# Rework of the middle node-tile pipeline between the second and third edge passes: bias addition, transposes, PSUM bank use and accumulator clearing

A Trainium2 kernel in raw Bass, reviewed for correctness before it was run.

## The reference

~~~python
import numpy as np
import jax
import jax.numpy as jnp
def _softmax(x, axis=-1):
    return jax.nn.softmax(x, axis=axis)
def _gelu(x):
    return jax.nn.gelu(x, approximate=True)
def _silu(x):
    return jax.nn.silu(x)
def _sigmoid(x):
    return jax.nn.sigmoid(x)
def _layernorm(x, axis=-1, eps=1e-05):
    m = jnp.mean(x, axis=axis, keepdims=True)
    v = jnp.var(x, axis=axis, keepdims=True)
    return (x - m) / jnp.sqrt(v + eps)
def _scatter_add(tgt, idx, src, axis=0):
    return tgt.at[idx].add(src)
def _segment_sum(src, seg, n):
    return jax.ops.segment_sum(src, seg, n)
kernel_name = 'mk_gnn_preln_d1_gnn_r16_1d33c8'
def setup_inputs(seed: int=0):
    np.random.seed(seed)
    _w = jnp.asarray
    def _rec_inputs():
        import jax
        import jax.numpy as jnp
        _gk = jax.random.key(seed)
        x = -4.079e-06 + 0.02 * jax.random.normal(jax.random.fold_in(_gk, 1), (6250, 128), jnp.float32)
        _s = jax.random.randint(jax.random.fold_in(_gk, 2), (50000,), 0, 6250, jnp.int32)
        _d = jax.random.randint(jax.random.fold_in(_gk, 3), (50000,), 0, 6250, jnp.int32)
        _loop = jnp.arange(6250, dtype=jnp.int32)
        src = jnp.concatenate([_s, _d, _loop])
        dst = jnp.concatenate([_d, _s, _loop])
        _o = jnp.argsort(dst, stable=True)
        src = src[_o]
        dst = dst[_o]
        return (x, src, dst)
    x, src, dst = _rec_inputs()
    def _L0_gnn_setup():
        import jax, jax.numpy as jnp
        import numpy as np
        N_NODES = 3125
        D = 128
        N_EDGES = 50000
        def _gcn_conv(x, src, dst, ew, W, b, n):
            h = x @ W
            loop = jnp.arange(n)
            s = jnp.concatenate([src, loop])
            d = jnp.concatenate([dst, loop])
            w = jnp.concatenate([ew, jnp.ones((n,), x.dtype)])
            deg = jax.ops.segment_sum(w, d, num_segments=n)
            dinv = jnp.where(deg > 0, jax.lax.rsqrt(deg), 0.0)
            norm = dinv[s] * w * dinv[d]
            out = jax.ops.segment_sum(h[s] * norm[:, None], d, num_segments=n)
            return out + b
        def _edge_encoder(x, src, dst, We, be):
            H = x.shape[-1]
            logits = x[src] @ We[:H] + x[dst] @ We[H:] + be
            return jax.nn.sigmoid(logits[:, 0])
        def _node_encoder(x, src, dst, ev, Wn, bn, n):
            agg = jax.ops.segment_sum(ev[:, None] * x[src], dst, num_segments=n)
            return jax.nn.relu(agg @ Wn + bn)
        key = jax.random.key(seed)
        ks = jax.random.split(key, 8)
        emb = jax.random.normal(ks[0], (N_NODES, D), jnp.float32) * 0.02
        emb = emb.at[0].set(0.0)
        edge_index = jax.random.randint(ks[1], (2, N_EDGES), 0, N_NODES, dtype=jnp.int64)
        W1 = jax.random.normal(ks[2], (D, 2 * D), jnp.float32) / np.sqrt(D)
        b1 = jnp.zeros((2 * D,), jnp.float32)
        We1 = jax.random.normal(ks[3], (4 * D, 1), jnp.float32) / np.sqrt(4 * D)
        be1 = jnp.zeros((1,), jnp.float32)
        Wn1 = jax.random.normal(ks[4], (2 * D, 2 * D), jnp.float32) / np.sqrt(2 * D)
        bn1 = jnp.zeros((2 * D,), jnp.float32)
        We2 = jax.random.normal(ks[5], (4 * D, 1), jnp.float32) / np.sqrt(4 * D)
        be2 = jnp.zeros((1,), jnp.float32)
        W2 = jax.random.normal(ks[6], (2 * D, D), jnp.float32) / np.sqrt(2 * D)
        b2 = jnp.zeros((D,), jnp.float32)
        return {'embedding': emb, 'edge_index': edge_index, 'W1': W1, 'b1': b1, 'We1': We1, 'be1': be1, 'Wn1': Wn1, 'bn1': bn1, 'We2': We2, 'be2': be2, 'W2': W2, 'b2': b2}
    _L0_gnn_all = _L0_gnn_setup()
    _L0_gnn_in = {k: v for k, v in _L0_gnn_all.items() if k in ('W1', 'b1', 'We1', 'be1', 'Wn1', 'bn1', 'We2', 'be2', 'W2', 'b2')}
    del _L0_gnn_all
    return {'x': x, 'src': src, 'dst': dst, 'L0_gnn_W1': _L0_gnn_in['W1'], 'L0_gnn_b1': _L0_gnn_in['b1'], 'L0_gnn_We1': _L0_gnn_in['We1'], 'L0_gnn_be1': _L0_gnn_in['be1'], 'L0_gnn_Wn1': _L0_gnn_in['Wn1'], 'L0_gnn_bn1': _L0_gnn_in['bn1'], 'L0_gnn_We2': _L0_gnn_in['We2'], 'L0_gnn_be2': _L0_gnn_in['be2'], 'L0_gnn_W2': _L0_gnn_in['W2'], 'L0_gnn_b2': _L0_gnn_in['b2']}
def reference(x, src, dst, L0_gnn_W1, L0_gnn_b1, L0_gnn_We1, L0_gnn_be1, L0_gnn_Wn1, L0_gnn_bn1, L0_gnn_We2, L0_gnn_be2, L0_gnn_W2, L0_gnn_b2):
    import jax
    import jax.numpy as jnp
    def _L0_gnn_ref(embedding, edge_index, W1, b1, We1, be1, Wn1, bn1, We2, be2, W2, b2):
        import jax, jax.numpy as jnp
        import numpy as np
        N_NODES = 3125
        D = 128
        N_EDGES = 50000
        def _gcn_conv(x, src, dst, ew, W, b, n):
            h = x @ W
            loop = jnp.arange(n)
            s = jnp.concatenate([src, loop])
            d = jnp.concatenate([dst, loop])
            w = jnp.concatenate([ew, jnp.ones((n,), x.dtype)])
            deg = jax.ops.segment_sum(w, d, num_segments=n)
            dinv = jnp.where(deg > 0, jax.lax.rsqrt(deg), 0.0)
            norm = dinv[s] * w * dinv[d]
            out = jax.ops.segment_sum(h[s] * norm[:, None], d, num_segments=n)
            return out + b
        def _edge_encoder(x, src, dst, We, be):
            H = x.shape[-1]
            logits = x[src] @ We[:H] + x[dst] @ We[H:] + be
            return jax.nn.sigmoid(logits[:, 0])
        def _node_encoder(x, src, dst, ev, Wn, bn, n):
            agg = jax.ops.segment_sum(ev[:, None] * x[src], dst, num_segments=n)
            return jax.nn.relu(agg @ Wn + bn)
        n = embedding.shape[0]
        src, dst = (edge_index[0], edge_index[1])
        ones_e = jnp.ones((src.shape[0],), embedding.dtype)
        h = _gcn_conv(embedding, src, dst, ones_e, W1, b1, n)
        nrm = jnp.sqrt(jnp.sum(h * h, axis=-1, keepdims=True))
        h = h / jnp.maximum(nrm, 1e-12)
        ev = _edge_encoder(h, src, dst, We1, be1)
        na = _node_encoder(h, src, dst, ev, Wn1, bn1, n)
        ev2 = _edge_encoder(na, src, dst, We2, be2)
        g = _node_encoder(na, src, dst, ev2, Wn1, bn1, n)
        out = _gcn_conv(g, src, dst, ev2, W2, b2, n)
        return out
    edge_index = jnp.stack([src, dst])
    h = jnp.maximum(_layernorm(x, axis=-1), 0.0)
    x = x + _L0_gnn_ref(h, edge_index, L0_gnn_W1, L0_gnn_b1, L0_gnn_We1, L0_gnn_be1, L0_gnn_Wn1, L0_gnn_bn1, L0_gnn_We2, L0_gnn_be2, L0_gnn_W2, L0_gnn_b2)
    return x
_drawn_inputs = setup_inputs
def setup_inputs(seed=0):
    import zlib
    import numpy as np
    out = dict(_drawn_inputs(seed))
    spreads = {'L0_gnn_b1': (0.0, 0.1), 'L0_gnn_bn1': (0.0, 0.1), 'L0_gnn_b2': (0.0, 0.1)}
    factors = {'L0_gnn_We1': 5.77}
    for name, (base, spread) in spreads.items():
        noise = np.random.default_rng([zlib.crc32(name.encode()), seed]).standard_normal(out[name].shape)
        drawn = base * np.exp(spread * noise) if base else spread * noise
        out[name] = jnp.asarray(drawn.astype(out[name].dtype))
    for name, factor in factors.items():
        out[name] = (out[name] * factor).astype(out[name].dtype)
    return out
~~~

## The kernel before

This version passed the check below.

Parts that the change does not touch are left out, as marked.

~~~python
from contextlib import ExitStack
import concourse.bass as bass
from concourse import mybir
PART = 128
NODES, FEAT = 6250, 128
HID = 2 * FEAT
EDGES = 106250
NODE_TILES = -(-NODES // PART)
LAST_ROWS = NODES - (NODE_TILES - 1) * PART
NODES_PAD = NODE_TILES * PART
EDGE_TILES = -(-EDGES // PART)
UNROLL = 16
LAG = 6
BLOCKS = -(-(EDGE_TILES - 1 + NODE_TILES) // PART)
TABLE = BLOCKS * PART
SPARE = NODE_TILES
PAD_DST = SPARE * PART
GROUP = 7
NODE_TURNS = NODE_TILES // GROUP
SHIFT = PART.bit_length() - 1
W_RING = 6
BANKS = 8
G_RING = 8
FIRST_AHEAD = 8
N_RING = 4
SOURCE, ONE = HID, HID + 1
ROW = HID + 2
ROW1 = FEAT + 2
WIDTH = (FEAT, FEAT + 1, ROW, FEAT)
SOURCES = (None, FEAT + 1, SOURCE)
TAB1_ACT = 2
PIECES = [(GROUP * i, GROUP) for i in range(NODE_TURNS - 1)] + [(NODE_TILES - GROUP, 4), (NODE_TILES - 3, 3)]
GATE_ROUNDS = -(-NODE_TILES // 4)
FIN_ACT = 4
HALF = 416
HALF_EACH = 4
HALF_PART = HALF // HALF_EACH
NUMBER = 1023
HALF_PAIRS = HALF + NODE_TILES - 1
LOW_TILES = 24
GROUPS, GROUP_TILES = 5, 5
DENSE_TILES = GROUPS * GROUP_TILES
EXTRA = 84
EXTRA_PAIRS = EXTRA + GROUP_TILES - 1
PASS_TILES = (HALF + EXTRA, HALF, HALF + EXTRA, HALF)
PASS_PAIRS = (HALF_PAIRS + EXTRA_PAIRS, HALF_PAIRS, HALF_PAIRS + EXTRA_PAIRS, HALF_PAIRS)
PASS_GROUPS = (GROUPS - 1, GROUPS, GROUPS - 1, GROUPS)
PASS_STEPS = [n * NODE_TILES for n in PASS_GROUPS]
ALL_PAIRS = -(-max(PASS_PAIRS) // UNROLL) * UNROLL
ALL_ENTRIES = -(-max(PASS_TILES) // UNROLL) * UNROLL
FIRST_TILES = PASS_GROUPS[0] * GROUP_TILES
BLOCK = GROUP_TILES * PART
CHUNK = 7
CHUNKS = sum(PASS_STEPS[1:]) // CHUNK
WINDOW = 8
WINDOWS = DENSE_TILES * PART // WINDOW
CELLS = WINDOW * NODE_TILES
APART = CELLS + WINDOW
SLOTS = HALF + WINDOWS
SLOT_PART = SLOTS // 2
SLOT_COLS = -(-SLOTS // PART)
QUAD = 4
PAIR_QUADS, SLOT_QUADS = PASS_PAIRS[0] // QUAD, SLOTS // QUAD
REGIONS, REGION = 5, 512
FIRST_BANKS = BANKS - REGIONS - 1
C_RING, LM_RING, S_RING = 3, 3, 3
C_TILE = NODE_TILES * PART
FLUSH = PART // WINDOW
FLUSHES = SLOTS // FLUSH
PIECE = 7
PIECES_EACH = NODE_TILES // PIECE
WIDE_RING, C_IN = 3, 2
SURE = HALF // FLUSH
PAIRS_FROM, PAIRS_EARLY = 2 * FLUSH, 320
DENSE_FROM = FLUSH * (SURE + GROUP_TILES + 2) + 10
PIECE_LAG, PIECE_SPLIT = 4, 4
LAST_SLOT = DENSE_FROM + FLUSH * (FIRST_TILES - 1) + 2 * PIECES_EACH + PIECE_LAG
TURNS = LAST_SLOT // QUAD + 1
DENSE_BANKS = GROUP_TILES
NARROW = (1, 3)
GATE_BANKS, GATE_TILES = 3, 4
NARROW_BANK = (0, 0, 0, 1, 1)
SHIFT_TILES, SHIFT_EVERY = 2, 4
CENTRED_FIRST = NODE_TILES // 2
SHIFTS = -(-NODE_TILES // SHIFT_TILES)
PAIR_BANKS = BANKS - DENSE_BANKS
LEAD = PAIR_BANKS - 1
GATE_LEAD = W_RING - 1
ADDED = [sum(PASS_PAIRS[:k]) + GROUP_TILES * sum(PASS_GROUPS[:k]) for k in (1, 2, 3, 4)]
FAR = 5000.0
# ... lines 91 to 105 left out
LN_EPS, NORM_EPS = 1e-05, 1e-12
def gnn_kernel(nc, x, src, dst, W1, b1, We1, be1, Wn1, bn1, We2, be2, W2, b2,
               ident_in, iota_in, last_row_in, node_no_in, pair_no_in, tile_no_in, slot_no_in, half_no_in, extra_no_in, out):
    fp32, bf16, f16, i32, u32, u16 = mybir.dt.float32, mybir.dt.bfloat16, mybir.dt.float16, mybir.dt.int32, mybir.dt.uint32, mybir.dt.uint16
    ALU = mybir.AluOpType
    ACT = mybir.ActivationFunctionType
    AX = mybir.AxisListType
    VEC, SCA, TEN, SYN, POO = (mybir.EngineType.DVE, mybir.EngineType.Activation, mybir.EngineType.PE, mybir.EngineType.SP,
                               mybir.EngineType.Pool)
    ctx = ExitStack()
    with ctx:
        def sb(name, shape, dt=fp32):
            return ctx.enter_context(nc.sbuf_tensor(name, shape, dt))
        def sem(name):
            return ctx.enter_context(nc.semaphore(name))
        row_floats = (FEAT, ROW1, ROW, FEAT)
        tables = [nc.dram_tensor(f"table{k + 1}", [NODES_PAD, w], fp32).ap() for k, w in enumerate(row_floats)]
        dst_s, src_s, dst_mid, src_mid = (nc.dram_tensor(n, [TABLE, PART], i32).ap() for n in ("dst_s", "src_s", "dst_mid", "src_mid"))
        counts = nc.dram_tensor("counts", [1 + DENSE_TILES, PART, C_TILE], u16).ap()
# ... lines 125 to 175 left out
        mean = sb("mean", [PART, NODE_TILES])
        dinv = roots[:, 1, :]
        dinv2 = sb("dinv2", [PART, NODE_TILES])
        att = sb("att", [PART, NODE_TILES, 2])
        norm_sq = sb("norm_sq", [PART, NODE_TILES])
        rnorm = sb("rnorm", [PART, NODE_TILES])
        row_scale = sb("row_scale", [PART, NODE_TILES])
        gate_dst = sb("gate_dst", [PART, NODE_TILES])
        carrier = sb("carrier", [PART, 1])
        credit = sb("credit", [PART, 10])
        rows = sb("rows", [PART, UNROLL, ROW])
        weights = sb("weights", [PART, 2 * QUAD, PART])
        gates = step1[:, 0:G_RING * PART].rearrange("p (u f) -> p u f", f=PART)
        def within(whole, at, shape, dt=fp32):
            size = 1
            for n in shape:
                size *= n
            words = size if dt in (fp32, i32) else size // 2
            part = whole[:, at:at + words]
            part = part if dt == fp32 else part.bitcast(dt)
            names = "abc"[:len(shape)]
            return part.rearrange(f"p ({' '.join(names)}) -> p {' '.join(names)}", **dict(zip(names, shape))) if len(shape) > 1 else part
        spare_rows = tab_area[:, :]
        in_half_tile = within(spare_rows[0:HALF_PART, :], 0, [HALF_EACH, HALF_PAIRS])
        half_src = within(spare_rows[0:HALF_PART, :], HALF_EACH * HALF_PAIRS, [HALF_EACH, PART], i32)
# ... lines 201 to 280 left out
        ps_high = ctx.enter_context(nc.psum_tensor("ps_high", [PART, REGIONS * REGION], fp32))
        ps = [ctx.enter_context(nc.psum_tensor(f"ps{i}", [PART, REGION], fp32)) for i in range(BANKS - REGIONS)] + [
# ... lines 283 to 302 left out
        centred, squared = sem("centred"), sem("squared")
        tab_ready, tab_stored = [sem(f"tab_ready{k}") for k in range(2)], [sem(f"tab_stored{k}") for k in range(4)]
        w1T_sent, w1T_ready, b1_rep_ready, w_prod, w_prod_ready = (
            sem(n) for n in ("w1T_sent", "w1T_ready", "b1_rep_ready", "w_prod", "w_prod_ready"))
        slots_free = sem("slots_free")
        landed = [sem(f"landed{u}") for u in range(UNROLL)]
        tiles_landed, pairs_done = ([sem(f"{n}{k}") for k in range(4)] for n in ("tiles_landed", "pairs_done"))
        weights_ready, gates_ready = sem("weights_ready"), sem("gates_ready")
        pairs_added = sem("pairs_added")
        odd_staged, even_staged = sem("odd_staged"), sem("even_staged")
        tiles_staged, tiles_sent, tiles_turned, tiles_done, tiles_read = (
            sem(n) for n in ("tiles_staged", "tiles_sent", "tiles_turned", "tiles_done", "tiles_read"))
        diag_ready, sums_turned, na_sent = (sem(n) for n in ("diag_ready", "sums_turned", "na_sent"))
        h_squared, normed, scale_chain, scale_ready, scaled, pool_scaled = (
            sem(n) for n in ("h_squared", "normed", "scale_chain", "scale_ready", "scaled", "pool_scaled"))
        acc_cleared, acc2_cleared = sem("acc_cleared"), sem("acc2_cleared")
        gate_rows_sent, gate_even_moved, gate_odd_moved = sem("gate_rows_sent"), sem("gate_even_moved"), sem("gate_odd_moved")
        scale1_ready, tab1_by_act = sem("scale1_ready"), sem("tab1_by_act")
        half_ready, low_sent, ld_half, ld_half_gather, ld_slots = (sem(n) for n in ("half_ready", "low_sent", "ld_half", "ld_half_gather", "ld_slots"))
        keys_ready, in_tile_ready, lo_ready, cols_sent, cols_taken = (
            sem(n) for n in ("keys_ready", "in_tile_ready", "lo_ready", "cols_sent", "cols_taken"))
        half_tile_ready, half_cols_sent, half_taken, tables_ready, half_rows_ready = (
            sem(n) for n in ("half_tile_ready", "half_cols_sent", "half_taken", "tables_ready", "half_rows_ready"))
        hots_ready, cells_cleared, cells_done, cells_copied, flushed = (
            sem(n) for n in ("hots_ready", "cells_cleared", "cells_done", "cells_copied", "flushed"))
# ... lines 328 to 350 left out
        def quad_loader(engine, *parts):
            loaded = []
            def load(end):
                while len(loaded) * QUAD < min(end, PASS_PAIRS[0]):
                    at = slice(len(loaded) * QUAD, (len(loaded) + 1) * QUAD)
# ... lines 356 to 509 left out
        def _(pool):
            nc.gpsimd.memset(xbuf[:, NODE_TILES - 1, :], 0.0).then_inc(pads_ready, 1)
            nc.gpsimd.memset(credit[:, 2:3], 0.0).then_inc(tiles_sent, GROUP)
            nc.gpsimd.memset(credit[:, 3:4], 0.0).then_inc(tiles_done, GROUP)
            nc.gpsimd.memset(credit[:, 4:5], 0.0).then_inc(tiles_read, GROUP)
            nc.gpsimd.memset(credit[:, 5:6], 0.0).then_inc(h_squared, GROUP)
            nc.gpsimd.memset(credit[:, 6:7], 0.0).then_inc(coarse_ready, GROUP)
            nc.gpsimd.memset(credit[:, 7:8], 0.0).then_inc(lb_idx_ready, 2)
            nc.gpsimd.memset(xbuf[:, SPARE, :], 0.0).then_inc(acc_cleared, 1)
            nc.gpsimd.memset(no_cells[:, :], 0.0).then_inc(acc_cleared, 1)
            nc.gpsimd.memset(minus[:, 0, :], -float(APART)).then_inc(acc_cleared, 1)
            nc.gpsimd.memset(minus[:, 1, :], -float(PART)).then_inc(acc_cleared, 1)
            pool.wait_ge(unsorted_ready, 1)
            with pool.If(load_unsorted(POO) > 0):
                for r, (_, _, dst_out, src_out) in enumerate(sort_rounds):
                    with pool.Fori(0, EDGE_TILES) as i:
                        pool.wait_ge(sort_pos_ready, i + (EDGE_TILES * r + 1))
                        pool.sem_inc(sort_walked, 1)
                        for c, to in enumerate((dst_out, src_out)):
                            nc.gpsimd.indirect_dma_start(to.rearrange("t e -> (t e)").unsqueeze(1), bass.IndirectOffsetOnAxis(ap=sort_pos[:, :], axis=0),
                                                         sort_key[:, c:c + 1], None).then_inc(sort_placed, 16)
            pool.wait_ge(edges_copied, 32)
            def gather_bounds(k, h):
                pool.wait_ge(lb_idx_ready, k + 3)
                pool.sem_inc(lb_begun, 1)
                for u in range(GROUP):
# ... lines 536 to 541 left out
            def gather_pass(k):
                pool.wait_ge(tab_stored[k], 16 * (NODE_TURNS if k == 0 else len(PIECES)))
                for t in range(PASS_TILES[k]):
                    ahead = min(UNROLL, FIRST_AHEAD + t // 4)
                    if t >= ahead:
                        pool.wait_ge(slots_free, tiles_before(k) + t - ahead + LAG + 1)
                    nc.gpsimd.indirect_dma_start(rows[:, t % UNROLL, 0:row_floats[k]], None, tables[k],
                                                 bass.IndirectOffsetOnAxis(ap=edge_src[:, t:t + 1], axis=0)).then_inc(landed[t % UNROLL], 16)
            def stage_turn(phase, acc, cols, i):
                for u in range(GROUP):
                    pool.wait_ge(tiles_sent, tile_count(phase, i, u) + 1)
                    nc.gpsimd.tensor_copy(staged[:, u, 0:cols].unsqueeze(1),
                                          acc[:, bass.ds(i * GROUP + u, 1), 0:cols]).then_inc(tiles_staged, 1)
            def scale_rows(i):
                t = bass.ds(i * GROUP, GROUP)
                pool.wait_ge(scale_ready, i + 1)
                nc.gpsimd.tensor_tensor(tabg[:, t, 0:FEAT], xbuf[:, t, :],
                                        row_scale[:, t].unsqueeze(2).to_broadcast([PART, GROUP, FEAT]), ALU.mult).then_inc(pool_scaled, 1)
            pool.wait_ge(setup_moved, 2)
            gather_pass(0)
            pool.wait_ge(pairs_added, ADDED[0])
            def clear_turn(i):
                nc.gpsimd.tensor_copy(accg[:, bass.ds(i * GROUP, GROUP), :],
                                      ident[:, PART:PART + 1].unsqueeze(2).to_broadcast([PART, GROUP, ROW1])).then_inc(acc2_cleared, 1)
            with pool.Fori(0, 2) as i:
                stage_turn(0, xbuf, FEAT, i)
                clear_turn(i)
            with pool.Fori(0, NODE_TURNS - 2) as i:
                stage_turn(0, xbuf, FEAT, i + 2)
                scale_rows(i)
                clear_turn(i + 2)
            scale_rows(NODE_TURNS - 2)
            nc.gpsimd.memset(accg[:, SPARE, :], 0.0).then_inc(acc2_cleared, 1)
            gather_pass(1)
            gather_pass(2)
            pool.wait_ge(pairs_added, ADDED[2])
            with pool.Fori(0, NODE_TURNS) as i:
                for u in range(1, GROUP, 2):
                    pool.wait_ge(tiles_sent, tile_count(2, i, u) + 1)
                    nc.gpsimd.tensor_copy(staged[:, u, :].unsqueeze(1), acc3[:, bass.ds(i * GROUP + u, 1), 0:HID]).then_inc(odd_staged, 1)
            gather_pass(3)
        @block.scalar
        def _(act):
            act.dma_start(order[:, 1, :], by_partition(1)).then_inc(ld_order, 16)
            act.dma_start(node_no[:, :], node_no_in).then_inc(ld_nodes, 16)
            act.dma_start(pair_no[:, :], pair_no_in).then_inc(ld_const, 16)
            act.dma_start(ident[:, 0:PART], ident_in).then_inc(ld_const, 16)
            act.dma_start(iota[:, :], iota_in).then_inc(ld_const, 16)
            act.dma_start(last_row[:, :], last_row_in).then_inc(ld_const, 16)
# ... lines 591 to 594 left out
            for h in range(2):
                act.activation(first_bc[:, h * (TABLE // 2):(h + 1) * (TABLE // 2)], ps[h][:, 0:TABLE // 2], ACT.Copy).then_inc(first_moved, 1)
            act.wait_ge(first_moved, 2)
            act.wait_ge(ld_nodes, 16)
# ... lines 599 to 605 left out
            with act.Fori(0, NODE_TURNS // 2) as i:
                sign_sums(i * 2 + 1, 1)
                sign_sums(i * 2 + 2, 0)
            act.dma_start(w1e[:, 0:HID], W1).then_inc(ld_w, 16)
            act.dma_start(wn1e[:, :, 0:HID], Wn1.rearrange("(c p) n -> p c n", p=PART)).then_inc(ld_w, 16)
            with nc.allow_non_contiguous_dma("columns of weights and biases"):
                for part, (a, b) in enumerate(((0, HID), (HID, 2 * HID))):
                    act.dma_start(we1[:, :, part], We1[a:b, 0].rearrange("(c p) -> p c", p=PART)).then_inc(ld_w, 16)
                    act.dma_start(wn1e[:, :, HID + part], We2[a:b, 0].rearrange("(c p) -> p c", p=PART)).then_inc(ld_w, 16)
                act.dma_start(b1_col[:, :], b1.rearrange("(c p) -> p c", p=PART)).then_inc(ld_w, 16)
                act.dma_start(bn1_col[:, :], bn1.rearrange("(c p) -> p c", p=PART)).then_inc(ld_w, 16)
            act.dma_start(b1e_bc[:, 0:HID], b1.partition_broadcast(PART)).then_inc(ld_w, 16)
            act.dma_start(w2[:, :, :], W2.rearrange("(c p) n -> p c n", p=PART)).then_inc(ld_w, 16)
            act.dma_start(b2_bc[:, :], b2.partition_broadcast(PART)).then_inc(ld_w, 16)
# ... lines 620 to 622 left out
            act.activation(edge_src[:, 0:HALF].rearrange("p (q k) -> p k q", k=HALF_EACH), ps[4][:, 0:HALF].rearrange("p (k q) -> p k q", k=HALF_EACH),
                           ACT.Copy).then_inc(setup_moved, 1)
            act.activation(edge_src[:, HALF:], ps[4][:, HALF:HALF + EXTRA], ACT.Copy).then_inc(setup_moved, 1)
            def square_inputs(begin, end):
                for j in range(begin, end):
                    act.activation(squares[:, j, :], xn[:, j, :], ACT.Square, accum_out=stat[:, 0, j:j + 1]).then_inc(squared, 1)
# ... lines 629 to 632 left out
            act.wait_ge(w1T_sent, 1)
            act.activation(w1T[:, :, :], ps[4][:, 0:HID].rearrange("p (c n) -> p c n", c=2), ACT.Copy).then_inc(w1T_ready, 1)
            for c in range(2):
                act.activation(b1_rep[:, c, :], ones[:, :], ACT.Copy, scale=b1_col[:, c:c + 1]).then_inc(b1_rep_ready, 1)
            act.wait_ge(centred, 2)
            square_inputs(CENTRED_FIRST, NODE_TILES)
# ... lines 639 to 771 left out
            def half_pass(k):
                low = load_half(SCA, 2, LOW_TILES)
                known = {}
                def gate(m):
# ... lines 776 to 781 left out
                    if m >= W_RING:
                        ins._wait_ge(pairs_done[k], m - W_RING + 2)
                    ins.then_inc(gates_ready, 1)
                def gate_block(it):
# ... lines 786 to 802 left out
                if k == 3:
                    act.wait_ge(tiles_read, GROUP + 3 * NODE_TILES)
                for it in range(2):
                    gate_block(it)
# ... lines 807 to 809 left out
                for it in range(PASS_STEPS[k]):
                    if k < 3:
                        for m in range(pairs_before(k, it), pairs_before(k, it + 1)):
                            if m + GATE_LEAD < PASS_PAIRS[k]:
                                gate(m + GATE_LEAD)
                    n = steps_before(k) + it
                    if n % CHUNK == 0 and n > 0 and n // CHUNK + 1 < CHUNKS:
                        load_counts(n // CHUNK + 1)
                    if it + 2 < PASS_STEPS[k]:
                        gate_block(it + 2)
            def turn_sums(j):
                act.wait_ge(tiles_sent, NODE_TILES + GROUP + j + 1)
                act.activation(staged[:, j % 3, 0:PART], ps[j % 2][:, 0:PART], ACT.Copy).then_inc(sums_turned, 1)
            def rectify_sums():
                for j in range(2):
                    turn_sums(j)
                for j in range(NODE_TILES):
                    act.wait_ge(na_sent, j + 1)
                    act.wait_ge(tiles_done, NODE_TILES + j + 1)
                    for c in range(2):
                        ins = act.activation(turned_sb[:, j % GROUP, c, :], ps[2 + j % 2][:, c * PART:(c + 1) * PART],
                                             ACT.Relu, bias=bn1_col[:, c:c + 1])
                    ins.then_inc(tiles_turned, 1)
                    if j + 2 < NODE_TILES:
                        turn_sums(j + 2)
            def rectify(phase):
                with act.Fori(0, NODE_TURNS) as i:
                    for u in range(GROUP):
                        act.wait_ge(tiles_sent, tile_count(phase, i, u) + (GROUP + 1))
                        act.wait_ge(tiles_done, tile_count(phase, i, u) + 1)
                        for c in range(2):
                            ins = act.activation(turned_sb[:, u, c, :], ps[4 + u % N_RING][:, c * PART:(c + 1) * PART],
                                                 ACT.Relu, bias=bn1_col[:, c:c + 1])
                        ins.then_inc(tiles_turned, 1)
            act.wait_ge(tiles_staged, NODE_TILES)
            act.wait_ge(flushed, 16 * FLUSHES)
            for c in range(2):
# ... lines 847 to 857 left out
            for j in range(GROUP * (NODE_TURNS - FIN_ACT), NODE_TILES):
                act.activation(acc4[:, j, :], acc4[:, j, :], ACT.Copy, scale=dinv2[:, j:j + 1]).then_inc(fin_scaled, 1)
        @block.tensor
        def _(pe):
            pe.wait_ge(const_ready, 1)
            pe.wait_ge(disorder_ready, 1)
            nc.tensor.matmul(ps[5][0:1, 0:1], disorder, ones[:, 0:1], start=True, stop=True).then_inc(disorder_sent, 1)
            pe.wait_ge(unsorted_ready, 1)
            with pe.If(load_unsorted(TEN) > 0):
                for r in range(2):
                    with pe.Fori(0, EDGE_TILES) as i:
                        pe.wait_ge(sort_hot_ready, i + (2 * EDGE_TILES * r + 1))
                        nc.tensor.matmul(ps[6][:, 0:PART], ones[:, :], sort_hot, start=True, stop=True).then_inc(sort_sent, 1)
                    pe.wait_ge(sort_based, 2 * r + 1)
                    nc.tensor.matmul(ps[7][:, 0:PART], sort_hot, sort_tri, start=True, stop=True).then_inc(sort_based, 1)
                    with pe.Fori(0, EDGE_TILES) as i:
                        pe.wait_ge(sort_hot_ready, i + (2 * EDGE_TILES * r + EDGE_TILES + 1))
                        nc.tensor.matmul(ps[6][:, 0:PART], ones[:, :], sort_hot, start=True, stop=True)
                        nc.tensor.matmul(ps[7][:, 0:PART], sort_tri, sort_hot, start=True, stop=True).then_inc(sort_sent, 1)
            pe.wait_ge(first_ready, 1)
            for h in range(2):
                last = nc.tensor.matmul(ps[h][:, 0:TABLE // 2], ones[0:1, :], first[0][:, h * (TABLE // 2):(h + 1) * (TABLE // 2)], start=True, stop=True)
            last.then_inc(first_sent, 1)
            pe.wait_ge(extra_at_ready, 1)
            nc.tensor.matmul(ps[6][:, 0:2], ones[0:1, :], half_f[0:1, 1:3], start=True, stop=True).then_inc(low_sent, 1)
            pe.wait_ge(ld_const, 64)
            pe.wait_ge(src_ready, 1)
            for k in range(HALF_EACH):
                last = nc.tensor.transpose(ps[4][:, k * HALF_PART:(k + 1) * HALF_PART], half_src_f[:, k, :], ident[0:HALF_PART, 0:HALF_PART])
            last.then_inc(setup_block, 1)
            pe.wait_ge(acc_cleared, 4)
            pe.wait_ge(ld_slots, 48)
            pe.wait_ge(first_moved, 2)
            pe.wait_ge(extra_tile_ready, 1)
            nc.tensor.transpose(ps[4][:, HALF:HALF + EXTRA], extra_src_f, ident[0:EXTRA, 0:EXTRA]).then_inc(setup_block, 1)
            at = slice(SLOT_PART, SLOT_PART + EXTRA_PAIRS)
            nc.tensor.matmul(ps[0][:, at], extra_key, in_extra, start=True, stop=False, skip_group_check=True)
# ... lines 895 to 1012 left out
            def half_pass(k):
                table = (None, tabg, tab2, tab4)[k]
                known = {}
                def multiply(m):
# ... lines 1017 to 1022 left out
                    nc.tensor.matmul(ps[DENSE_BANKS + m % PAIR_BANKS][:, 0:WIDTH[k]], weights[:, m % W_RING, :],
                                     rows[:, bass.ds(known["slots"][m % UNROLL], 1), 0:WIDTH[k]].rearrange("p o f -> p (o f)"),
                                     start=True, stop=True)._wait_ge(weights_ready, weights_before(k) + m + 1).then_inc(pairs_done[k], 1)
                def multiply_block(it):
                    n, g, h = steps_before(k) + it, it // NODE_TILES, it % NODE_TILES
# ... lines 1028 to 1040 left out
            def broadcast_gates(phase):
                for t in range(GATE_ROUNDS):
# ... lines 1043 to 1048 left out
                    last.then_inc(gate_rows_sent, 1)
            def node_tiles(phase, turn, product):
                def tile(i, u, last=False):
                    if u < GROUP - 1:
                        turn(i, u + 1, tile_count(phase, i, u + 1))
# ... lines 1054 to 1060 left out
                for u in range(GROUP):
                    tile(NODE_TURNS - 1, u, last=u == GROUP - 1)
            def turn1(i, u, m):
                pe.wait_ge(tiles_staged, m + 1)
                pe.wait_ge(tiles_read, m + (GROUP + 1 - bank_gap(u)))
                nc.tensor.transpose(ps[u % N_RING][:, ROW:ROW + PART], staged[:, u, 0:FEAT], ident[:, 0:PART]).then_inc(tiles_sent, 1)
            def product1(i, u, m):
                pe.wait_ge(tiles_turned, m + 1)
                nc.tensor.matmul(ps[u % N_RING][:, 0:ROW], turned_sb[:, u, 0, :], w1e[:, :], start=True, stop=True, skip_group_check=True).then_inc(tiles_done, 1)
            def middle_tiles():
                pe.wait_ge(pairs_added, ADDED[1])
                def turn(j):
                    if j >= 2:
                        pe.wait_ge(sums_turned, j - 1)
                    nc.tensor.transpose(ps[j % 2][:, 0:PART], accg[:, j, 0:FEAT], ident[:, 0:PART]).then_inc(tiles_sent, 1)
                def sums_product(j):
                    pe.wait_ge(sums_turned, j + 1)
                    pe.wait_ge(diag_ready, j + 1)
                    if j >= 2:
                        pe.wait_ge(tiles_turned, NODE_TILES + j - 1)
                    for c in range(2):
                        at = slice(c * PART, (c + 1) * PART)
                        nc.tensor.matmul(ps[2 + j % 2][:, at], w1n[:, at], staged[:, j % 3, 0:PART], start=True, stop=False, skip_group_check=True)
                        last = nc.tensor.matmul(ps[2 + j % 2][:, at], b1n_bc[:, at], weights[:, j % W_RING, :], start=False, stop=True, skip_group_check=True)
                    last.then_inc(na_sent, 1)
                def product(j):
                    pe.wait_ge(tiles_turned, NODE_TILES + j + 1)
                    if j >= N_RING:
                        pe.wait_ge(tiles_read, GROUP + NODE_TILES + j - N_RING + 1)
                    for c in range(2):
                        last = nc.tensor.matmul(ps[4 + j % N_RING][:, 0:ROW], turned_sb[:, j % GROUP, c, :], wn1e[:, c, :], start=(c == 0), stop=(c == 1))
                    last.then_inc(tiles_done, 1)
                turn(0)
                turn(1)
                sums_product(0)
                for j in range(NODE_TILES):
                    if j + 2 < NODE_TILES:
                        turn(j + 2)
                    if j + 1 < NODE_TILES:
                        sums_product(j + 1)
                    product(j)
            def turn3(i, u, m):
                if u % 2:
                    pe.wait_ge(odd_staged, i * (GROUP // 2) + (u // 2 + 1))
                else:
                    pe.wait_ge(even_staged, i * (GROUP - GROUP // 2) + (u // 2 + 1))
                transpose2(u)
            def transpose2(u):
                for c in range(2):
                    last = nc.tensor.transpose(ps[4 + u % N_RING][:, c * PART:(c + 1) * PART], staged[:, u, c * PART:(c + 1) * PART], ident[:, 0:PART])
                last.then_inc(tiles_sent, 1)
            def product2(right):
                def product(i, u, m):
                    pe.wait_ge(tiles_turned, m + 1)
                    pe.wait_ge(tiles_read, m + (GROUP + 1 - bank_gap(u)))
                    n = right.shape[2]
                    for c in range(2):
# ... lines 1118 to 1127 left out
            middle_tiles()
            pe.wait_ge(tiles_read, GROUP + 2 * NODE_TILES)
            broadcast_gates(1)
            half_pass(2)
# ... lines 1132 to 1134 left out
        def _(v):
# ... lines 1136 to 1147 left out
            v.wait_ge(disorder_sent, 1)
            nc.vector.tensor_single_scalar(unsorted[:, :], ps[5][0:1, 0:1], 1.0, ALU.min).then_inc(unsorted_ready, 1)
            v.wait_ge(unsorted_ready, 1)
            with v.If(load_unsorted(VEC) > 0):
                v.wait_ge(ld_const, 64)
                nc.vector.tensor_scalar(sort_tri, iota[:, :], pair_no[:, 0:1], None, ALU.is_gt).then_inc(sort_added, 1)
                for r in range(2):
                    counting, placing = 2, 5
                    round_steps = 3 + EDGE_TILES * (counting + placing)
                    def digits(loaded, step):
# ... lines 1158 to 1161 left out
                        v.wait_ge(sort_step, step + 2)
                        nc.vector.tensor_scalar(sort_hot, iota[:, :], sort_digit_f, None, ALU.is_equal).then_inc(sort_hot_ready, 1)
                    def add_counts(tiles):
                        v.wait_ge(sort_sent, tiles)
# ... lines 1166 to 1443 left out
            def half_pass(k, acc):
# ... lines 1445 to 1506 left out
                v.wait_ge(pairs_added, ADDED[k])
            def spread_gates(phase):
                for t in range(1, GATE_ROUNDS, 2):
                    v.wait_ge(gate_rows_sent, GATE_ROUNDS * phase + t + 1)
# ... lines 1511 to 1513 left out
            def hidden(i, u):
# ... lines 1515 to 1518 left out
                nc.vector.scalar_tensor_tensor(hbuf[:, u, :], ps[u % N_RING][:, 0:ROW], scale, b1e_bc[:, :],
                                               ALU.mult, ALU.add).then_inc(tiles_read, 1)
            def scales(i, step):
                t = bass.ds(i * GROUP, GROUP)
                if step == 0:
                    v.wait_ge(normed, i + 1)
                    nc.vector.tensor_single_scalar(rnorm[:, t], rnorm[:, t], NORM_EPS, ALU.max).then_inc(scale_chain, 1)
                elif step == 1:
                    v.wait_ge(scale_chain, i * 4 + 1)
# ... lines 1528 to 1535 left out
                else:
                    v.wait_ge(scale_chain, i * 4 + 4)
                    nc.vector.tensor_scalar(gate_dst[:, t], gate_dst[:, t], be[:, 0:1], None, ALU.add).then_inc(scaled, 1)
            for u in range(GROUP):
                hidden(0, u)
# ... lines 1541 to 1545 left out
            for step in range(4):
                scales(NODE_TURNS - 1, step)
            v.wait_ge(scale_ready, NODE_TURNS)
            for lo, n in PIECES[NODE_TURNS - 1:]:
                nc.vector.tensor_tensor(tabg[:, lo:lo + n, 0:FEAT], xbuf[:, lo:lo + n, :],
                                        row_scale[:, lo:lo + n].unsqueeze(2).to_broadcast([PART, n, FEAT]), ALU.mult).then_inc(tab_ready[1], 1)
            v.wait_ge(scaled, NODE_TURNS)
            v.wait_ge(pool_scaled, NODE_TURNS - 1)
            v.wait_ge(tab_ready[1], len(PIECES) - NODE_TURNS + 1)
            spread_gates(0)
            v.wait_ge(acc2_cleared, NODE_TURNS + 1)
            half_pass(1, accg)
            def diagonal(j):
                if j >= W_RING:
                    v.wait_ge(na_sent, j - W_RING + 1)
                nc.vector.tensor_scalar(weights[:, j % W_RING, :], ident[:, 0:PART], accg[:, j, FEAT:FEAT + 1], None, ALU.mult).then_inc(diag_ready, 1)
            diag_lead = W_RING // 2
            for j in range(diag_lead):
                diagonal(j)
            v.wait_ge(tab_stored[1], 16 * len(PIECES))
            nc.vector.memset(tab3[:, :, ONE:ONE + 1], 1.0)
            def last_reader(i):
                end = GROUP * ROW * (i + 1) - 1
                return max((end - at_accg) // ROW1, 2 * i + 1)
            for j in range(NODE_TILES):
                if j + diag_lead < NODE_TILES:
                    diagonal(j + diag_lead)
                v.wait_ge(tiles_done, j + (NODE_TILES + GROUP + 1))
                nc.vector.tensor_scalar(gate_dst[:, j:j + 1], ps[4 + j % N_RING][:, HID + 1:ROW], be[:, 1:2], None, ALU.add)
                nc.vector.tensor_copy(tab3[:, j, 0:HID + 1], ps[4 + j % N_RING][:, 0:HID + 1]).then_inc(tiles_read, 1)
                for i in range(NODE_TURNS):
                    if last_reader(i) == j:
                        nc.vector.tensor_copy(acc3[:, GROUP * i:GROUP * (i + 1), :],
                                              ident[:, PART:PART + 1].unsqueeze(2).to_broadcast([PART, GROUP, ROW])).then_inc(acc_cleared, 1)
            v.wait_ge(acc_cleared, 4 + NODE_TURNS)
            spread_gates(1)
            half_pass(2, acc3)
            def stage_even(i, u):
                v.wait_ge(tiles_sent, tile_count(2, i, u) + 1)
                nc.vector.tensor_copy(staged[:, u, :].unsqueeze(1), acc3[:, bass.ds(i * GROUP + u, 1), 0:HID]).then_inc(even_staged, 1)
            ahead = 4
            for u in range(0, ahead, 2):
                stage_even(0, u)
            nc.vector.tensor_single_scalar(stat[:, 0, :], acc3[:, 0:NODE_TILES, ONE], 1.0, ALU.add).then_inc(sqrt_need, 1)
            rooted(2)
            chain(nc.vector.reciprocal(dinv2[:, :], dinv2[:, :]))
            def scale4(i, u):
                j = i * GROUP + u
                v.wait_ge(tiles_done, j + (2 * NODE_TILES + GROUP + 1))
                nc.vector.tensor_scalar(tab4[:, bass.ds(j, 1), :].rearrange("p o f -> p (o f)"), ps[u % N_RING][:, 0:FEAT],
                                        dinv2[:, bass.ds(j, 1)], None, ALU.mult).then_inc(tiles_read, 1)
            with v.Fori(0, NODE_TURNS - 1) as i:
                for u in range(GROUP):
# ... lines 1599 to 1616 left out
def kernel(x, src, dst, L0_gnn_W1, L0_gnn_b1, L0_gnn_We1, L0_gnn_be1, L0_gnn_Wn1, L0_gnn_bn1,
# ... lines 1618 to 1637 left out
    arrays = {
# ... lines 1639 to 1642 left out
        "iota": np.tile(np.arange(PART, dtype=np.float32), (PART, 1)),
# ... lines 1644 to 1647 left out
        "slot_no": np.tile(np.arange(SLOTS, dtype=np.float32), (PART, 1)),
# ... lines 1649 to 1653 left out
    for name, a in arrays.items():
        a = np.ascontiguousarray(a)
        given[f"in_{name}"] = a
        args.append(nc.dram_tensor(f"in_{name}", a.shape, mb.dt.from_np(a.dtype), kind="ExternalInput").ap())
    result = nc.dram_tensor("out_nodes", (NODES, FEAT), mb.dt.float32, kind="ExternalOutput").ap()
# ... lines 1659 to 1661 left out
~~~

## The change

The middle stage used to add the gated bias on the tensor engine, through a diagonal matrix and one extra matmul per half. It now multiplies the turned sums by `w1n` in one matmul, adds `b1n_bc` times the gate sum on the vector engine with one `scalar_tensor_tensor`, and transposes the result back for the ReLU. The stages are software-pipelined over banks 1 to 3, with bank 0 left to the first transpose. Clearing `acc3` moves from the vector engine to the otherwise idle GpSimd, and the vector engine spreads the second set of gates before it waits for the clears.

~~~diff
--- before.py
+++ after.py
@@ -184,8 +184,9 @@
         carrier = sb("carrier", [PART, 1])
         credit = sb("credit", [PART, 10])
         rows = sb("rows", [PART, UNROLL, ROW])
         weights = sb("weights", [PART, 2 * QUAD, PART])
+        biased_sums = weights[:, :, :].rearrange("p (s c) f -> p s (c f)", c=2)
         gates = step1[:, 0:G_RING * PART].rearrange("p (u f) -> p u f", f=PART)
         def within(whole, at, shape, dt=fp32):
             size = 1
             for n in shape:
@@ -311,9 +312,9 @@
         pairs_added = sem("pairs_added")
         odd_staged, even_staged = sem("odd_staged"), sem("even_staged")
         tiles_staged, tiles_sent, tiles_turned, tiles_done, tiles_read = (
             sem(n) for n in ("tiles_staged", "tiles_sent", "tiles_turned", "tiles_done", "tiles_read"))
-        diag_ready, sums_turned, na_sent = (sem(n) for n in ("diag_ready", "sums_turned", "na_sent"))
+        biased, biased_turned, sums_turned, na_sent = (sem(n) for n in ("biased", "biased_turned", "sums_turned", "na_sent"))
         h_squared, normed, scale_chain, scale_ready, scaled, pool_scaled = (
             sem(n) for n in ("h_squared", "normed", "scale_chain", "scale_ready", "scaled", "pool_scaled"))
         acc_cleared, acc2_cleared = sem("acc_cleared"), sem("acc2_cleared")
         gate_rows_sent, gate_even_moved, gate_odd_moved = sem("gate_rows_sent"), sem("gate_even_moved"), sem("gate_odd_moved")
@@ -572,8 +573,15 @@
                 clear_turn(i + 2)
             scale_rows(NODE_TURNS - 2)
             nc.gpsimd.memset(accg[:, SPARE, :], 0.0).then_inc(acc2_cleared, 1)
             gather_pass(1)
+            def last_reader(i):
+                end = GROUP * ROW * (i + 1) - 1
+                return max((end - at_accg) // ROW1, 2 * i + 1)
+            for i in range(NODE_TURNS):
+                pool.wait_ge(tiles_read, GROUP + NODE_TILES + min(last_reader(i), NODE_TILES - 1) + 1)
+                nc.gpsimd.tensor_copy(acc3[:, GROUP * i:GROUP * (i + 1), :],
+                                      ident[:, PART:PART + 1].unsqueeze(2).to_broadcast([PART, GROUP, ROW])).then_inc(acc_cleared, 1)
             gather_pass(2)
             pool.wait_ge(pairs_added, ADDED[2])
             with pool.Fori(0, NODE_TURNS) as i:
                 for u in range(1, GROUP, 2):
@@ -818,21 +826,28 @@
                     if it + 2 < PASS_STEPS[k]:
                         gate_block(it + 2)
             def turn_sums(j):
                 act.wait_ge(tiles_sent, NODE_TILES + GROUP + j + 1)
-                act.activation(staged[:, j % 3, 0:PART], ps[j % 2][:, 0:PART], ACT.Copy).then_inc(sums_turned, 1)
+                if j >= 3:
+                    act.wait_ge(na_sent, j - 2)
+                act.activation(staged[:, j % 3, 0:PART], ps[0][:, 0:PART], ACT.Copy).then_inc(sums_turned, 1)
             def rectify_sums():
-                for j in range(2):
-                    turn_sums(j)
-                for j in range(NODE_TILES):
-                    act.wait_ge(na_sent, j + 1)
+                def rectify_turned(j):
+                    act.wait_ge(biased_turned, j + 1)
                     act.wait_ge(tiles_done, NODE_TILES + j + 1)
                     for c in range(2):
-                        ins = act.activation(turned_sb[:, j % GROUP, c, :], ps[2 + j % 2][:, c * PART:(c + 1) * PART],
+                        ins = act.activation(turned_sb[:, j % GROUP, c, :], ps[1 + j % 3][:, HID + c * PART:HID + (c + 1) * PART],
                                              ACT.Relu, bias=bn1_col[:, c:c + 1])
                     ins.then_inc(tiles_turned, 1)
+                for j in range(4):
+                    turn_sums(j)
+                for j in range(2):
+                    rectify_turned(j)
+                for j in range(NODE_TILES):
+                    if j + 4 < NODE_TILES:
+                        turn_sums(j + 4)
                     if j + 2 < NODE_TILES:
-                        turn_sums(j + 2)
+                        rectify_turned(j + 2)
             def rectify(phase):
                 with act.Fori(0, NODE_TURNS) as i:
                     for u in range(GROUP):
                         act.wait_ge(tiles_sent, tile_count(phase, i, u) + (GROUP + 1))
@@ -1069,36 +1084,41 @@
                 nc.tensor.matmul(ps[u % N_RING][:, 0:ROW], turned_sb[:, u, 0, :], w1e[:, :], start=True, stop=True, skip_group_check=True).then_inc(tiles_done, 1)
             def middle_tiles():
                 pe.wait_ge(pairs_added, ADDED[1])
                 def turn(j):
-                    if j >= 2:
-                        pe.wait_ge(sums_turned, j - 1)
-                    nc.tensor.transpose(ps[j % 2][:, 0:PART], accg[:, j, 0:FEAT], ident[:, 0:PART]).then_inc(tiles_sent, 1)
+                    if j >= 1:
+                        pe.wait_ge(sums_turned, j)
+                    nc.tensor.transpose(ps[0][:, 0:PART], accg[:, j, 0:FEAT], ident[:, 0:PART]).then_inc(tiles_sent, 1)
                 def sums_product(j):
                     pe.wait_ge(sums_turned, j + 1)
-                    pe.wait_ge(diag_ready, j + 1)
-                    if j >= 2:
-                        pe.wait_ge(tiles_turned, NODE_TILES + j - 1)
+                    if j >= 3:
+                        pe.wait_ge(tiles_turned, NODE_TILES + j - 2)
+                    nc.tensor.matmul(ps[1 + j % 3][:, 0:HID], staged[:, j % 3, 0:PART], w1n[:, :], start=True, stop=True).then_inc(na_sent, 1)
+                def turn_biased(j):
+                    pe.wait_ge(biased, j + 1)
                     for c in range(2):
-                        at = slice(c * PART, (c + 1) * PART)
-                        nc.tensor.matmul(ps[2 + j % 2][:, at], w1n[:, at], staged[:, j % 3, 0:PART], start=True, stop=False, skip_group_check=True)
-                        last = nc.tensor.matmul(ps[2 + j % 2][:, at], b1n_bc[:, at], weights[:, j % W_RING, :], start=False, stop=True, skip_group_check=True)
-                    last.then_inc(na_sent, 1)
+                        last = nc.tensor.transpose(ps[1 + j % 3][:, HID + c * PART:HID + (c + 1) * PART], biased_sums[:, j % 4, c * PART:(c + 1) * PART], ident[:, 0:PART])
+                    last.then_inc(biased_turned, 1)
                 def product(j):
                     pe.wait_ge(tiles_turned, NODE_TILES + j + 1)
                     if j >= N_RING:
                         pe.wait_ge(tiles_read, GROUP + NODE_TILES + j - N_RING + 1)
                     for c in range(2):
                         last = nc.tensor.matmul(ps[4 + j % N_RING][:, 0:ROW], turned_sb[:, j % GROUP, c, :], wn1e[:, c, :], start=(c == 0), stop=(c == 1))
                     last.then_inc(tiles_done, 1)
                 turn(0)
-                turn(1)
-                sums_product(0)
+                for j in range(3):
+                    turn(j + 1)
+                    sums_product(j)
+                for j in range(2):
+                    turn_biased(j)
                 for j in range(NODE_TILES):
+                    if j + 4 < NODE_TILES:
+                        turn(j + 4)
+                    if j + 3 < NODE_TILES:
+                        sums_product(j + 3)
                     if j + 2 < NODE_TILES:
-                        turn(j + 2)
-                    if j + 1 < NODE_TILES:
-                        sums_product(j + 1)
+                        turn_biased(j + 2)
                     product(j)
             def turn3(i, u, m):
                 if u % 2:
                     pe.wait_ge(odd_staged, i * (GROUP // 2) + (u // 2 + 1))
@@ -1554,32 +1574,26 @@
             v.wait_ge(tab_ready[1], len(PIECES) - NODE_TURNS + 1)
             spread_gates(0)
             v.wait_ge(acc2_cleared, NODE_TURNS + 1)
             half_pass(1, accg)
-            def diagonal(j):
-                if j >= W_RING:
-                    v.wait_ge(na_sent, j - W_RING + 1)
-                nc.vector.tensor_scalar(weights[:, j % W_RING, :], ident[:, 0:PART], accg[:, j, FEAT:FEAT + 1], None, ALU.mult).then_inc(diag_ready, 1)
-            diag_lead = W_RING // 2
-            for j in range(diag_lead):
-                diagonal(j)
+            def bias_sums(j):
+                v.wait_ge(na_sent, j + 1)
+                if j >= 4:
+                    v.wait_ge(biased_turned, j - 3)
+                nc.vector.scalar_tensor_tensor(biased_sums[:, j % 4, :], b1n_bc[:, :], accg[:, j, FEAT:FEAT + 1], ps[1 + j % 3][:, 0:HID],
+                                               ALU.mult, ALU.add).then_inc(biased, 1)
+            for j in range(3):
+                bias_sums(j)
             v.wait_ge(tab_stored[1], 16 * len(PIECES))
             nc.vector.memset(tab3[:, :, ONE:ONE + 1], 1.0)
-            def last_reader(i):
-                end = GROUP * ROW * (i + 1) - 1
-                return max((end - at_accg) // ROW1, 2 * i + 1)
             for j in range(NODE_TILES):
-                if j + diag_lead < NODE_TILES:
-                    diagonal(j + diag_lead)
+                if j + 3 < NODE_TILES:
+                    bias_sums(j + 3)
                 v.wait_ge(tiles_done, j + (NODE_TILES + GROUP + 1))
                 nc.vector.tensor_scalar(gate_dst[:, j:j + 1], ps[4 + j % N_RING][:, HID + 1:ROW], be[:, 1:2], None, ALU.add)
                 nc.vector.tensor_copy(tab3[:, j, 0:HID + 1], ps[4 + j % N_RING][:, 0:HID + 1]).then_inc(tiles_read, 1)
-                for i in range(NODE_TURNS):
-                    if last_reader(i) == j:
-                        nc.vector.tensor_copy(acc3[:, GROUP * i:GROUP * (i + 1), :],
-                                              ident[:, PART:PART + 1].unsqueeze(2).to_broadcast([PART, GROUP, ROW])).then_inc(acc_cleared, 1)
+            spread_gates(1)
             v.wait_ge(acc_cleared, 4 + NODE_TURNS)
-            spread_gates(1)
             half_pass(2, acc3)
             def stage_even(i, u):
                 v.wait_ge(tiles_sent, tile_count(2, i, u) + 1)
                 nc.vector.tensor_copy(staged[:, u, :].unsqueeze(1), acc3[:, bass.ds(i * GROUP + u, 1), 0:HID]).then_inc(even_staged, 1)
~~~

## The check

The check is the build for the chip, then a run in the instruction-level simulator with its race detector on. The run must end, and the outputs must be finite and agree with the reference within bounds. The ways it can end:

A. it passes
B. a data race: two accesses to the same memory (SBUF, PSUM or DRAM) that nothing orders, a PSUM bank conflict among them
C. a semaphore race: a wait that different increments can meet, or an increment or clear that is not ordered with a wait and can change what the wait sees
D. deadlock or hang: instructions wait on each other for ever, whether the build finds the cycle, the simulator stops, or the run times out
E. NaN or inf turns up in an output or on the way
F. wrong values: finite, but they differ from the reference by more than the check allows
G. a read of memory that was never written or still holds another tile's data, or an access out of bounds
H. the build refuses the kernel: no space, an operand or instruction that the hardware rules do not allow, or a check of the builder such as low-precision accumulation
I. the chip stops the program with an error

## The review, before the run

**PSUM banks 1 to 3.** Each tile uses one bank, `ps[1 + j % 3]`, four times.
- PE writes columns 0:256 and raises `na_sent`.
- DVE reads them behind `v.wait_ge(na_sent, j + 1)` and raises `biased`.
- PE writes columns 256:512 behind `pe.wait_ge(biased, j + 1)` and raises `biased_turned`.
- ACT reads those behind `act.wait_ge(biased_turned, j + 1)` and raises `tiles_turned`.

Reuse by tile j waits for `NODE_TILES + j - 2`, which is exactly the ReLU of tile j-3. No two engines share a bank unordered. HID + 2*PART = 512 fills one bank.

**Bank 0.** `turn(j)` waits `sums_turned >= j`, which is the ACT copy of tile j-1. That is safe. Entry to all banks is behind `pairs_added, ADDED[1]`, as before.

**`staged` ring of 3.** `turn_sums(j)` waits `na_sent >= j - 2`, which is `sums_product(j-3)`, the last reader of that slot. That is safe.

**`biased_sums` over `weights`.** Eight slots of 128 become four of 256. `bias_sums(j)` waits `biased_turned >= j - 3`, which is the transpose of j-4. The earlier pass has finished with `weights` because DVE ends it on `ADDED[1]`. Pass 2 rewrites `weights` only after DVE has seen `tiles_done` of tile 48, which follows the last transpose.

**Deadlock.**
- PE trip j needs `sums_turned` j+4 (ACT trip j-1), ReLU j (ACT trip j-2), `biased` j+3 (DVE trip j-1) and the DVE copy of j-4.
- ACT trip j needs `turn(j+4)` and `turn_biased(j+2)`, both in PE trip j ahead of `product(j)`, and `tiles_done` for tile j-5.
- DVE trip j needs `sums_product(j+3)`, `biased_turned` j and `product(j)`, all in PE trip j or earlier.

In the prologue, ACT performs four turns and then ReLU 0 and 1. PE performs turns 0 to 3, sums 0 to 2 and back-transposes 0 and 1. The dependence is acyclic. The guards j+2, j+3 and j+4 give 49 of each step, and the `tiles_sent` and `tiles_turned` totals are unchanged.

**Clearing `acc3` on GpSimd.** `tiles_read` starts with a credit of GROUP and gains NODE_TILES in phase 0. The wait `GROUP + NODE_TILES + last_reader(i) + 1` therefore means the `tab3` copy of tile `last_reader(i)` is done. By then that tile's transpose and `bias_sums` are complete through `tiles_done`.

If `accg` follows a 50-tile `xbuf` (offset 6400), the last readers are 1, 3, 5, 7, 20, 34 and 48. The old loop could only have reached 4 + NODE_TURNS if all were at most 48, so the `min` is harmless. `gather_pass(1)` already waits for all of `tab_stored[1]`.

`acc_cleared` gets 4 plus 7 from one engine, and `half_pass(2)` still waits for 11. The clears need nothing from `gather_pass(2)`, so placing them ahead of it cannot lock.

**`spread_gates(1)` before the wait.** PE broadcasts only after `GROUP + 2 * NODE_TILES` reads, so `gate_dst` is complete and the banks are free. The spread result is needed during pass 2 alongside `acc3`, so it should not share that memory. Phase 0 already uses this order.

**Values.** `staged.T @ w1n` is the transpose of the old product. The diagonal matmul gave `b1n_bc[node, h] * accg[node, FEAT]`, which is what `scalar_tensor_tensor` computes. It has one PSUM input, and operand order matches the use in `hidden`. Everything starts at partition 0, and every slot read was written first.

**DVE now reads `b1n_bc`.** PE previously read it at this step, and DVE waits on `na_sent` from a PE point that must already follow the write. This closes the ordering unless PE's order came only through `diag_ready`. That would mean DVE wrote `b1n_bc` itself or had already waited for its writer, which the many later cross-engine waits also cover.

**Least trust.** `sums_product` drops `skip_group_check=True`, while `product1`, which also shares a bank with a transpose, keeps it. Each group here starts and stops in a single matmul, and that matmul's columns are read before a later start. The Trainium skill's PSUM page says a start clears bits over the bank, not data. Pair matmuls and adjacent transposes in one bank already do without the flag. The hidden widths of `w1n` and `b1n_bc` are a smaller doubt.

Chances: A 87, B 4, C 1, D 2, E 1, F 1, G 1, H 2, I 1.

Forecast: A.

## The result

The version passed the check. It also gave the right result on a Trainium2 chip.

## Which parts matter

Each of these was run through the same check:

- the change without its part at lines 576 to 834 (from `gather_pass(2)`) of the kernel before: failed with a data race ("PsumBankConflict: PSUM bank conflict (core 0): Activation READ(ps1) and the earlier PE WRITE(ps1) both use PSUM bank 6, partitions 0-31, and nothing orders them: the earlier instruction is PE instruction #5088 and engine Activation is only synchronized with PE instructions through #5087. Two engines may not access one 2048-byte PSUM bank within the same 32-partition quadrant at the same time, reads included and whether or not their bytes overlap (here partitions 0-127 on PE and 0-127 on Activation): the bank is one single-ported RAM per partition and the")

## Why

The riskiest change is the use of the PSUM banks, and the run with a part left out bears on it directly. That run dropped both the GpSimd clears and the Activation rewrite, and kept the new tensor-engine and vector code.

In the tensor-engine prologue, `turn(0)`, `turn(1)` and `sums_product(0)` stand in that order. All turns now write `ps[0]`, and `sums_product(0)` writes `ps[1 + 0 % 3]`, which is `ps[1]`. The old `turn_sums(1)` reads `ps[j % 2]`, also `ps[1]`, after a `tiles_sent` wait that reaches no further than `turn(1)`. The message says Activation is synchronized "only" through PE #5087, while the earlier write is #5088. That fits `turn(1)` followed by `sums_product(0)`. In the full change `turn_sums` reads `ps[0][:, 0:PART]`, so reader and writer agree again.

**Banks 1 to 3.** For tile j the order is:
- the matmul into columns 0:256, which raises `na_sent`;
- the vector read behind `v.wait_ge(na_sent, j + 1)`;
- the transposes into columns 256:512 behind `pe.wait_ge(biased, j + 1)`;
- the ReLU behind `act.wait_ge(biased_turned, j + 1)`.

The next user of the bank is tile j + 3. Its `pe.wait_ge(tiles_turned, NODE_TILES + j - 2)` asks, for tile 3, for 50 increments: 49 of the first phase and ReLU 0. A threshold one lower would let the matmul of tile 3 write a bank that ReLU 0 may still be reading (not run).

**Bank 0.** `pe.wait_ge(sums_turned, j)` in `turn(j)` is met by the copy of tile j - 1. The old test `j >= 2` with `j - 1` suited two banks; kept for one bank it would leave turn 1 unordered against copy 0 (not run).

**SBUF rings.** The middle stage uses `staged` as a ring of three slots (`j % 3`), and `act.wait_ge(na_sent, j - 2)` means the matmul of tile j - 3 has read its slot. `biased_sums` has four slots, and `v.wait_ge(biased_turned, j - 3)` means the transpose of tile j - 4 is done.

**Pipeline depth.** In the tensor-engine code `turn_biased(0)` stands before `sums_product(3)`. ReLU 0 needs the former, and the latter waits for ReLU 0. A prologue with `sums_product(3)` ahead of `turn_biased(0)` would leave the tensor engine waiting for `tiles_turned` 50 while Activation waits for a `biased_turned` increment issued later in that same stream (not run).

**Clears of `acc3`.** GpSimd waits for `tiles_read` at `GROUP + NODE_TILES + last_reader + 1`. That is the credit of 7, the 49 reads of the first phase, then the `tab3` copy of the last reader. In vector order this copy follows `bias_sums` of that tile, and through `tiles_done` it follows that tile's `turn`. Leaving out the credit would let a clear start seven tiles early, and where it overlaps `accg` that can be over rows still to be read (not run). The seven clears plus the first four increments meet `4 + NODE_TURNS`.

**Values.** `staged` holds features by nodes, so the matmul gives nodes by 256. `scalar_tensor_tensor` adds `b1n_bc` times the gate column, and the transposes restore the layout that `bn1_col` needs.

The evidence does not settle each ordering separately. Only the bank disagreement was shown to fail. The clears were in the omitted part too, but the run stopped at the bank conflict and says nothing of them alone. `at_accg`, the writer of `b1n_bc` and the last line of the body of `spread_gates` stand in lines left out, so for those the pass of the whole is the evidence.

## On a chip

The version also gave the right result on a Trainium2 chip, though how many runs that was is not shown. The Trainium skill's PSUM page says colliding reads can return wrong data near the edge of the overlap window even without an error. A right result shows what the timing of that run gave, so it is weaker evidence of bank order than the simulator's race detector, which reported nothing.

## The review in hindsight

The forecast was right. The deciding step was the walk through the four uses of `ps[1 + j % 3]`, closed with "Reuse by tile j waits for `NODE_TILES + j - 2`, which is exactly the ReLU of tile j-3", together with the separate check of bank 0. The run with a part left out failed in just this area, where the Activation and tensor-engine code must name the same bank.

The place of least trust was given to the dropped `skip_group_check=True`. The rule of the group check is not printed, so that doubt was fair, and the pass settles it. The run with a part left out shows that the bank numbers must agree across engines, which the review had checked; it does not show that the review should have doubted them.

One weakness is real: the point on `b1n_bc` ended with "the many later cross-engine waits also cover", without naming a line. The writer stands in lines left out, so the review should have named the wait it relied on or marked the point open. The layout of `accg` was rightly marked with an "if".

## What to carry to other kernels

When a pipeline is given new PSUM banks, list for each bank every engine that touches it, and check that both ends name the same index and that the wait covers the exact instruction. In the run with a part left out, the reader named a bank that the tensor-engine instruction just past the reach of its wait had written. By the Trainium skill's PSUM page, order must hold per bank and quadrant, so disjoint columns of one bank do not help. When a ring changes depth, recompute each reuse threshold from the last reader on every engine that reads the slot, with starting credits counted in.
